# A change to a kernel

A Trainium2 kernel in raw Bass. Each change is traced through the code before it is run; then its result is given, and at the end why.

## The inputs

From the reference program:

~~~python
kernel_name = 'mk_adaln_d1_jaxref_r2_1c199f'
~~~

The reference program's inputs, by name, type and shape:

~~~text
L0_attn_x: float32 [1, 8192, 512]
L0_attn_Wq: float32 [1024, 512]
L0_attn_Wk: float32 [1024, 512]
L0_attn_Wv: float32 [1024, 512]
L0_attn_Wo: float32 [512, 1024]
L0_attn_Wg: float32 [1024, 512]
L0_attn_Wog: float32 [1024, 512]
L0_attn_Wd: float32 [16, 512]
L0_attn_bd: float32 [16]
L0_attn_norm_w: float32 [1024]
L0_ffn_W_r: float32 [512, 512]
L0_ffn_W_k: float32 [512, 512]
L0_ffn_W_v: float32 [512, 512]
L0_ffn_mu_r: float32 [512]
L0_ffn_mu_k: float32 [512]
L0_c: float32 [1, 512]
L0_wmod: float32 [512, 3072]
~~~

## The kernel

This version passes the check below. Parts that the changes do not touch are left out, as marked.

~~~python
from contextlib import ExitStack
import concourse.bass as bass
from concourse import mybir
F32 = mybir.dt.float32
F32R = mybir.dt.float32r
BF16 = mybir.dt.bfloat16
ALU = mybir.AluOpType
ACT = mybir.ActivationFunctionType
P = 128
DM = 512
HID = 1024
H = 16
DH = HID // H
TOK = 8192
CH = 128
NC = 2
T = NC * CH
NT = TOK // T
KD = DM // P
NP = HID // P
# ... lines 21 to 29 left out
def three_passes(nc, out, w_hi, w_lo, x_hi, x_lo, first, last):
    nc.tensor.matmul(out, w_hi, x_hi, start=first, stop=False)
    nc.tensor.matmul(out, w_hi, x_lo, start=False, stop=False)
    return nc.tensor.matmul(out, w_lo, x_hi, start=False, stop=last)
def prepare(nc, t, jobs, name, first=None):
# ... lines 35 to 37 left out
    before = lambda flags, n: sum(flags[:n])
    banks_before = lambda n: 4 * (n - before(is_mod, n))
    with ExitStack() as ctx:
# ... lines 41 to 48 left out
        if first:
            NV = 2 * KD + NP
# ... lines 51 to 57 left out
        def _(sp):
            for n, job in enumerate(jobs):
# ... lines 60 to 66 left out
                if n == 0 and first:
                    sp.dma_start(c_col[:, :], first["c"].rearrange("a (p t) -> (a p) t", t=KD)).then_inc(s["small"], 16)
                    sp.dma_start(wd_rows[:, :], first["wd"]).then_inc(s["small"], 16)
                    for vec, r0, rows in (("mu_r", 0, KD), ("mu_k", KD, KD), ("norm_w", 2 * KD, NP)):
# ... lines 71 to 139 left out
        def _(act):
# ... lines 141 to 144 left out
            for n, job in enumerate(jobs):
                if is_mod[n]:
                    continue
                for k, (hi, _, col_scale) in enumerate(job[2]):
                    m = banks_before(n) + k
                    bank_ready(act, n, k)
                    if col_scale is None:
                        nc.scalar.copy(hi, bank[m % NB][:, :]).then_inc(s["hi"], 1)
                    else:
                        nc.scalar.activation(hi, bank[m % NB][:, :], ACT.Copy, scale=col_scale).then_inc(s["hi"], 1)
        @block.vector
        def _(dve):
            if first:
                nc.vector.memset(t["ones"][:, :], 1.0).then_inc(s["filled"], 1)
                nc.vector.memset(t["minus_half"][:, :], -0.5)
                nc.vector.memset(t["zeros"][:, :], 0.0)
                dve.wait_ge(s["exp"], 1)
                nc.vector.tensor_scalar(silu[:, 1, :], silu[:, 0, :], 1.0, None, ALU.add).then_inc(s["one"], 1)
                dve.wait_ge(s["one"], 1)
                nc.vector.reciprocal(silu[:, 2, :], silu[:, 1, :]).then_inc(s["one"], 1)
                dve.wait_ge(s["one"], 2)
                nc.vector.tensor_tensor(t["silu_c"][:, :], c_col[:, :], silu[:, 2, :], ALU.mult).then_inc(s["silu"], 1)
                dve.wait_ge(s["masks"], 1)
                nc.vector.tensor_copy(t["after_r"][:, :], t["after"][:, :])
            steps = 0
            for n, job in enumerate(jobs):
                if is_mod[n]:
                    v, m = job[1], before(is_mod, n)
                    dve.wait_ge(s["read"], n + 1)
                    nc.vector.tensor_copy(t["mod"][:, v, :], mod_ps[m % 2][:, 0:KD]).then_inc(s["mod_out"], 1)
                    dve.wait_ge(s["mod_out"], m + 1)
                    g = t["mod"][:, v, :]
                    if v in (CA, CB):
                        nc.vector.tensor_scalar(t["ca1" if v == CA else "cb1"][:, :], g, 1.0, None, ALU.add)
                    if v in (GA, GB):
                        nc.vector.tensor_scalar(sign[:, 0, :], g, 0.0, 2.0, ALU.is_ge, ALU.mult)
                        nc.vector.scalar_tensor_tensor(out=sign[:, 1, :], in0=g, scalar=-1.0, in1=g, op0=ALU.mult,
                                                       op1=ALU.max).then_inc(s["step"], 1)
                        dve.wait_ge(s["step"], steps + 1)
                        nc.vector.tensor_scalar(sign[:, 2, :], sign[:, 1, :], 0.25, None, ALU.max)
                        nc.vector.tensor_scalar(sign[:, 3, :], sign[:, 0, :], -1.0, None, ALU.add).then_inc(s["step"], 1)
                        dve.wait_ge(s["step"], steps + 2)
                        steps += 2
                        nc.vector.tensor_tensor(t["ga" if v == GA else "gb"][:, :], sign[:, 2, :], sign[:, 3, :],
                                                ALU.mult).then_inc(s["gate"], 1)
                        dve.wait_ge(s["gate"], steps // 2)
                    continue
                for k, (hi, lo, col_scale) in enumerate(job[2]):
                    m = banks_before(n) + k
                    dve.wait_ge(s["hi"], m + 1)
                    if col_scale is None:
                        nc.vector.tensor_tensor(lo, bank[m % NB][:, :], hi.bitcast(F32),
                                                ALU.subtract).then_inc(s["lo"], 1)
                    else:
                        nc.vector.scalar_tensor_tensor(out=lo, in0=bank[m % NB][:, :], scalar=col_scale,
                                                       in1=hi.bitcast(F32), op0=ALU.mult,
                                                       op1=ALU.subtract).then_inc(s["lo"], 1)
                if n == 1 and first:
                    dve.wait_ge(s["wd"], 1)
                    wd_t = wd_ps[:, 0:KD * H].rearrange("p (k h) -> p k h", k=KD)
                    nc.vector.tensor_copy(t["wd_hi"][:, :, :], wd_t).then_inc(s["wd_hi"], 1)
                    dve.wait_ge(s["wd_hi"], 1)
                    nc.vector.tensor_tensor(t["wd_lo"][:, :, :], wd_t, t["wd_hi"][:, :, :].bitcast(F32), ALU.subtract)
                    vecs = wd_ps[:, KD * H:KD * H + NV]
                    nc.vector.tensor_copy(t["mu"][:, :, :],
                                          vecs[:, 0:2 * KD].rearrange("p (m k) -> p m k", m=2)).then_inc(s["mu"], 1)
                    nc.vector.tensor_copy(t["norm_w"][:, :], vecs[:, 2 * KD:])
                    dve.wait_ge(s["mu"], 1)
                    nc.vector.tensor_scalar(t["one_minus_mu"][:, :, :], t["mu"][:, :, :], -1.0, 1.0, ALU.mult, ALU.add)
KINDS = "gqk"
USES = [(kind, b) for b in range(4) for kind in KINDS] + [("v", 0), ("v", 1)]
USES += [(kind, b) for b in range(4, NP) for kind in KINDS] + [("v", 2), ("v", 3)]
BY_ACT = [u for u in USES if u[0] != "k"]
NU, NA = len(USES), len(BY_ACT)
def attention_pass(nc, t, W, x_v, o_v):
    with ExitStack() as ctx:
        def sb(name, shape, dt=F32):
            return ctx.enter_context(nc.sbuf_tensor(name, shape, dt))
        def ps(name, shape):
            return ctx.enter_context(nc.psum_tensor(name, shape, F32))
        x = sb("x", [P, NC, DM])
        hT = sb("hT", [P, KD, T])
        h_hi = sb("h_hi", [P, KD, T], F32R)
# ... lines 228 to 234 stand in the diff
        prob = sb("prob", [P, 4, CH])
        r_hi = sb("r_hi", [P, NC, 2, CH], F32R)
        r_lo = sb("r_lo", [P, NC, 2, CH], F32R)
        state = sb("state", [P, NP, P])
        mid = sb("mid", [P, P])
        kw = sb("kw", [P, NC, P])
        inter = sb("inter", [P, NC, P])
        gate = sb("gate", [P, 3, T])
        stats = sb("stats", [P, NC, 6])
        mv = sb("mv", [P, NC, 2])
        var_eps = sb("var_eps", [P, NC])
        rstd = sb("rstd", [P, NC])
        zt = sb("zt", [H, 5, T])
        g_raw = sb("g_raw", [P, NC * H])
        g_hi = sb("g_hi", [P, NC * H], F32R)
        g_lo = sb("g_lo", [P, NC * H], F32R)
        w_new = sb("w_new", [P, 3, NC * H])
        w_cur = sb("w_cur", [P, 3, NC, H])
        tick = sb("tick", [P, 2])
        psA = ps("psA", [P, 4, CH])
        psS = ps("psS", [P, 4, CH])
        psK = ps("psK", [P, 4, P])
        psO = ps("psO", [P, 4, P])
        psJ = [ps(f"psJ{n}", [P, 512]) for n in range(2)]
        psT = ps("psT", [P, KD, T])
        psZ = psT[0:H, 0, :]
# ... lines 261 to 267 stand in the diff
            if u < 0:
                i, u = i - 1, u + NU
                if isinstance(i, int) and i < 0:
                    return
            kind, b = USES[u]
            if kind == "k":
                hold(eng, s["k"], NP * i + b + 1)
            else:
                hold(eng, s["by_act"], NA * i + BY_ACT.index(USES[u]) + 1)
        def proj_done(i, use):
            return NU * i + USES.index(use) + 1
        def act_done(i, use):
            return NA * i + BY_ACT.index(use) + 1
        def sp_tile(sp, i, gla, proj, prep):
            j = i - 1
            if prep:
                hold(sp, s["xT"], KD * (i + 1))
                sp.dma_start(x[:, :, :], x_v[i + 1]).then_inc(s["x"], 16)
            if gla:
                for p in range(NP):
                    sp.wait_ge(s["o"], NP * j + p + 1)
                    sp.dma_start(o_v[j, :, :, p * P:(p + 1) * P], o[:, p % 2, :, :]).then_inc(store[p % 2], 16)
        @block.sync
        def _(sp):
            sp.dma_start(x[:, :, :], x_v[0]).then_inc(s["x"], 16)
            sp_tile(sp, 0, False, True, True)
            sp_tile(sp, 1, True, True, True)
            with sp.Fori(2, NT - 1) as i:
                sp_tile(sp, i, True, True, True)
            sp_tile(sp, NT - 1, True, True, False)
            sp_tile(sp, NT, True, False, False)
            for n in range(2):
                sp.wait_ge(store[n], 16 * NP // 2 * NT)
        def project(i, kind, b, pe):
            u = USES.index((kind, b))
            bank = psJ[u % 2]
            if u == 0:
                pe.wait_ge(s["h_lo"], i + 1)
            evacuated(pe, i, u - 2)
            for k in range(KD):
                if kind == "v":
                    c, half = b % 2, b // 2
                    hh, hl = (a[:, k, c * CH:(c + 1) * CH] for a in (h_hi, h_lo))
                    wh, wl = (a[:, k, half * 512:(half + 1) * 512] for a in W["v"])
                    last = three_passes(nc, bank[:, :], hh, hl, wh, wl, k == 0, k == KD - 1)
                else:
                    wh, wl = (a[:, k, b * P:(b + 1) * P] for a in W[kind])
                    last = three_passes(nc, bank[:, 0:T], wh, wl, h_hi[:, k, :], h_lo[:, k, :], k == 0, k == KD - 1)
            last.then_inc(s["proj"], 1)
        def turn_x(pe, n):
            pe.wait_ge(s["xn"], NC * (n + 1))
            hold(pe, s["hT"], KD * n)
            hold(pe, s["w_new"], n)
            for k in range(KD):
                for c in range(NC):
                    last = nc.tensor.transpose(psT[:, k, c * CH:(c + 1) * CH], x[:, c, k * P:(k + 1) * P],
                                               t["ident"][:, :])
                last.then_inc(s["xT"], 1)
        def pe_tile(pe, i, gla, proj, prep):
            j = i - 1
            for p in range(NP):
                n = NP * j + p
                if gla:
                    pe.wait_ge(s["r"], n + 1)
                    hold(pe, s["e"], n)
# ... lines 333 to 344 stand in the diff
                    for c in range(NC):
                        last = nc.tensor.transpose(psK[:, c, :], kg[:, p, c * CH:(c + 1) * CH], t["ident"][:, :])
                    last.then_inc(s["kT"], 1)
                if p == 0 and gla:
                    project(j, "v", 2, pe)
                if p > 0 and proj:
                    project(i, "g", p - 1, pe)
                if gla:
                    pe.wait_ge(s["kw"], n + 1)
                    pe.wait_ge(s["by_act"], act_done(j, ("v", 1 + 2 * (p // 4))) if p else act_done(j, ("v", 1)))
                    for c in range(NC):
                        last = nc.tensor.matmul(psK[:, 2 + c, :], kw[:, c, :], v[:, c, p * P:(p + 1) * P],
                                                start=True, stop=True)
                    last.then_inc(s["inc"], 1)
                    pe.wait_ge(s["prob"], n + 1)
                    hold(pe, s["o"], n)
                    for c in range(NC):
                        for h in range(2):
                            nc.tensor.matmul(psO[:, c, h * DH:(h + 1) * DH], prob[:, 2 * c + h, :],
                                             v[:, c, p * P + h * DH:p * P + (h + 1) * DH], start=True, stop=True)
                    nc.tensor.matmul(psO[:, 2, :], q[:, p, 0:CH], state[:, p, :], start=True,
                                     stop=True).then_inc(s["pv"], 1)
                if p == 0 and gla:
                    project(j, "v", 3, pe)
                if p > 0 and proj:
                    project(i, "q", p - 1, pe)
                    if p == 4:
                        pe.wait_ge(s["gT"], i + 1)
                    project(i, "k", p - 1, pe)
                if gla:
                    pe.wait_ge(s["mid"], n + 1)
                    nc.tensor.matmul(psO[:, 3, :], q[:, p, CH:T], mid[:, :], start=True, stop=True).then_inc(s["gla"], 1)
                if p == 1 and proj:
                    for k in range(KD):
                        last = three_passes(nc, psZ, t["wd_hi"][:, k, :], t["wd_lo"][:, k, :], h_hi[:, k, :],
                                            h_lo[:, k, :], k == 0, k == KD - 1)
                    last.then_inc(s["z"], 1)
                if p == 4 and proj:
                    for c in range(NC):
                        last = nc.tensor.transpose(psG[:, c * H:(c + 1) * H], zt[:, 4, c * CH:(c + 1) * CH],
                                                   t["ident"][0:H, 0:H])
                    last.then_inc(s["g_turned"], 1)
                if p == 5 and proj:
                    pe.wait_ge(s["g_raw"], i + 1)
                    for n3, m in enumerate(("upto", "after", "ones")):
                        last = nc.tensor.matmul(psC[:, n3 * NC * H:(n3 + 1) * NC * H], t[m][:, :], g_raw[:, :],
                                                start=True, stop=True)
                    last.then_inc(s["cum"], 1)
                if p == 4 and proj:
                    project(i, "v", 0, pe)
                    project(i, "v", 1, pe)
                if p == 6 and prep:
                    turn_x(pe, i + 1)
            if proj:
                for kind in KINDS:
                    project(i, kind, NP - 1, pe)
        @block.tensor
        def _(pe):
            turn_x(pe, 0)
            pe_tile(pe, 0, False, True, True)
            pe_tile(pe, 1, True, True, True)
            with pe.Fori(2, NT - 1) as i:
                pe_tile(pe, i, True, True, True)
            pe_tile(pe, NT - 1, True, True, False)
            pe_tile(pe, NT, True, False, False)
        def affine_h(act, n):
            hold(act, s["h_lo"], n)
            for k in range(KD):
                act.wait_ge(s["xT"], KD * n + 2 * (k // 2) + 2)
                nc.scalar.activation(hT[:, k, :], psT[:, k, :], ACT.Identity, bias=t["mod"][:, SA, k:k + 1],
                                     scale=t["ca1"][:, k:k + 1]).then_inc(s["hT"], 1)
        def copy_v(act, i, b):
            c, half = b % 2, b // 2
            act.wait_ge(s["proj"], proj_done(i, ("v", b)))
            hold(act, s["gla"], NP * (i - 1) + 4 * (half + 1))
            nc.scalar.copy(v[:, c, half * 512:(half + 1) * 512],
                           psJ[USES.index(("v", b)) % 2][:, :]).then_inc(s["by_act"], 1)
        def copy_qg(act, i, b):
            act.wait_ge(s["proj"], proj_done(i, ("g", b)))
            hold(act, s["gate2"], NP * i + b)
            nc.scalar.activation(gate[:, 0, :], psJ[USES.index(("g", b)) % 2][:, 0:T], ACT.Exp,
                                 scale=-1.0).then_inc(s["by_act"], 1)
# ... lines 427 to 438 stand in the diff
                n = NP * j + p
                if gla:
                    act.wait_ge(s["a"], n + 1)
# ... lines 442 to 450 stand in the diff
                if p > 0 and proj:
                    copy_qg(act, i, p - 1)
                if p == 2 and proj:
                    act.wait_ge(s["softin"], i + 1)
                    nc.scalar.activation(zt[:, 2, :], zt[:, 1, :], ACT.Exp).then_inc(s["e1"], 1)
                    act.wait_ge(s["e1"], i + 1)
                    nc.scalar.activation(zt[:, 3, :], zt[:, 2, :], ACT.Ln, bias=1.0).then_inc(s["l"], 1)
                if p == 4 and proj:
                    copy_v(act, i, 0)
                    copy_v(act, i, 1)
                if p == 6 and proj:
                    act.wait_ge(s["cum"], i + 1)
                    hold(act, s["cur"], i)
                    nc.scalar.activation(w_new[:, :, :], psC.rearrange("p (a b) -> p a b", a=3),
                                         ACT.Exp).then_inc(s["w_new"], 1)
                if p == 6 and prep:
                    affine_h(act, i + 1)
# ... lines 468 to 474 stand in the diff
            act.wait_ge(s["zero"], 1)
            act_tile(act, 0, False, True, True)
            act_tile(act, 1, True, True, True)
            with act.Fori(2, NT - 1) as i:
                act_tile(act, i, True, True, True)
            act_tile(act, NT - 1, True, True, False)
            act_tile(act, NT, True, False, False)
        def norm_stats(dve, n):
            dve.wait_ge(s["x"], 16 * (n + 1))
            for c in range(NC):
                last = nc.vector.bn_stats(stats[:, c, :], x[:, c, :])
            last.then_inc(s["stats"], 1)
            dve.wait_ge(s["stats"], n + 1)
            nc.vector.memset(tick[:, 0:1], 0.0)
            for c in range(NC):
                last = nc.vector.bn_aggr(mv[:, c, :], stats[:, c, :])
            last.then_inc(s["mv"], 1)
            dve.wait_ge(s["mv"], n + 1)
            nc.vector.tensor_scalar(var_eps[:, :], mv[:, :, 1], LN_EPS, None, ALU.add).then_inc(s["var_eps"], 1)
        def norm_x(dve, n):
            dve.wait_ge(s["rstd"], n + 1)
            for c in range(NC):
                nc.vector.tensor_scalar(x[:, c, :], x[:, c, :], mv[:, c, 0:1], rstd[:, c:c + 1], ALU.subtract,
                                        ALU.mult).then_inc(s["xn"], 1)
        def split_h(dve, i):
            dve.wait_ge(s["hT"], KD * (i + 1))
            hold(dve, s["proj"], NU * i)
            nc.vector.tensor_copy(h_hi[:, :, :], hT[:, :, :]).then_inc(s["h_hi"], 1)
            dve.wait_ge(s["h_hi"], i + 1)
            nc.vector.tensor_tensor(h_lo[:, :, :], hT[:, :, :], h_hi[:, :, :].bitcast(F32),
                                    ALU.subtract).then_inc(s["h_lo"], 1)
        def gate_start(dve, i, b):
            dve.wait_ge(s["by_act"], act_done(i, ("g", b)))
            nc.vector.tensor_scalar(gate[:, 1, :], gate[:, 0, :], 1.0, None, ALU.add).then_inc(s["gate1"], 1)
            dve.wait_ge(s["gate1"], NP * i + b + 1)
            nc.vector.reciprocal(gate[:, 2, :], gate[:, 1, :]).then_inc(s["gate2"], 1)
        def gate_end(dve, i, b):
            dve.wait_ge(s["gate2"], NP * i + b + 1)
            dve.wait_ge(s["proj"], proj_done(i, ("k", b)))
# ... lines 514 to 519 stand in the diff
                n = NP * j + p
                if gla:
                    if p == 0:
                        dve.wait_ge(s["cur"], i)
                    dve.wait_ge(s["kT"], n + 1)
                    hold(dve, s["inc"], n)
                    nc.vector.tensor_tensor(
                        kw[:, :, :].rearrange("p c (h d) -> p c h d", h=2),
                        psK[:, 0:2, :].rearrange("p c (h d) -> p c h d", h=2),
                        w_cur[:, 1, :, 2 * p:2 * p + 2].unsqueeze(3).to_broadcast([P, NC, 2, DH]),
                        ALU.mult).then_inc(s["kw"], 1)
                    dve.wait_ge(s["mask"], n + 1)
                    dve.wait_ge(s["score"], n + 1)
                    hold(dve, s["pv"], n)
                    nc.vector.tensor_tensor(prob[:, :, :], decay[:, :, :], psS[:, :, :], ALU.mult).then_inc(s["prob"], 1)
                    dve.wait_ge(s["inc"], n + 1)
                    hold(dve, s["gla"], n)
                    for h in range(2):
                        r = slice(h * DH, (h + 1) * DH)
                        last = nc.vector.scalar_tensor_tensor(
# ... lines 540 to 545 stand in the diff
                    dve.wait_ge(s["mid"], n + 1)
                    dve.wait_ge(s["pv"], n + 1)
                    for h in range(2):
                        r = slice(h * DH, (h + 1) * DH)
                        last = nc.vector.scalar_tensor_tensor(
                            out=state[r, p, r], in0=mid[r, r], scalar=w_cur[r, 2, 1, 2 * p + h:2 * p + h + 1],
                            in1=psK[r, 3, r], op0=ALU.mult, op1=ALU.add)
                    last.then_inc(s["state"], 1)
                if p == 0 and proj:
                    split_h(dve, i)
                if p == 2 and proj:
                    dve.wait_ge(s["z"], i + 1)
                    nc.vector.tensor_scalar(zt[:, 0, :], psZ, t["bd"][:, 0:1], None, ALU.add).then_inc(s["zb"], 1)
                    dve.wait_ge(s["zb"], i + 1)
                    nc.vector.scalar_tensor_tensor(out=zt[:, 1, :], in0=zt[:, 0, :], scalar=-1.0, in1=zt[:, 0, :],
                                                   op0=ALU.mult, op1=ALU.min).then_inc(s["softin"], 1)
                if p == 3 and proj:
                    dve.wait_ge(s["l"], i + 1)
                    nc.vector.scalar_tensor_tensor(out=zt[:, 1, :], in0=zt[:, 0, :], scalar=0.0, in1=zt[:, 3, :],
                                                   op0=ALU.max, op1=ALU.add).then_inc(s["soft"], 1)
                    dve.wait_ge(s["soft"], i + 1)
                    nc.vector.tensor_scalar(zt[:, 4, :], zt[:, 1, :], -1.0, None, ALU.mult).then_inc(s["gT"], 1)
                if p == 5 and proj:
                    dve.wait_ge(s["g_turned"], i + 1)
                    nc.vector.tensor_copy(g_raw[:, :], psG).then_inc(s["g_raw"], 1)
                if p == 7 and proj:
                    hold(dve, s["r"], NP * i if gla else 0)
                    dve.wait_ge(s["g_raw"], i + 1)
                    nc.vector.tensor_copy(g_hi[:, :], g_raw[:, :]).then_inc(s["g_hi"], 1)
                    dve.wait_ge(s["g_hi"], i + 1)
                    nc.vector.tensor_tensor(g_lo[:, :], g_raw[:, :], g_hi[:, :].bitcast(F32),
                                            ALU.subtract).then_inc(s["g"], 1)
                if p == 4 and prep:
                    norm_stats(dve, i + 1)
                if p == 5 and prep:
                    norm_x(dve, i + 1)
                if p > 0 and proj:
                    gate_end(dve, i, p - 1)
                if gla:
                    dve.wait_ge(s["gla"], n + 1)
                    nc.vector.tensor_tensor(
                        inter[:, :, :].rearrange("p c (h d) -> p c h d", h=2),
                        psO[:, 2:4, :].rearrange("p c (h d) -> p c h d", h=2),
                        w_cur[:, 0, :, 2 * p:2 * p + 2].unsqueeze(3).to_broadcast([P, NC, 2, DH]),
                        ALU.mult).then_inc(s["inter"], 1)
                    dve.wait_ge(s["inter"], n + 1)
                    hold(dve, store[p % 2], 16 * (NP // 2 * j + p // 2))
                    nc.vector.tensor_tensor(o[:, p % 2, :, :], inter[:, :, :], psO[:, 0:2, :], ALU.add).then_inc(s["o"], 1)
            if proj:
                dve.wait_ge(s["w_new"], i + 1)
                nc.vector.tensor_copy(w_cur[:, :, :, :].rearrange("p a c h -> p (a c h)"),
# ... lines 597 to 607 stand in the diff
            dve_tile(dve, 0, False, True, True)
            dve_tile(dve, 1, True, True, True)
            with dve.Fori(2, NT - 1) as i:
                dve_tile(dve, i, True, True, True)
            dve_tile(dve, NT - 1, True, True, False)
            dve_tile(dve, NT, True, False, False)
        def rsqrt(pool, n):
            pool.wait_ge(s["var_eps"], n + 1)
            nc.gpsimd.tensor_tensor(rstd[:, :], var_eps[:, :], t["minus_half"][:, 0:NC], ALU.pow).then_inc(s["rstd"], 1)
        def spread_g(pool, i, p):
            if p == 0:
                pool.wait_ge(s["g"], i + 1)
            hold(pool, s["a"], NP * i + p)
            for dst, g in ((r_hi, g_hi), (r_lo, g_lo)):
                gg = g[:, :].bitcast(F32).rearrange("p (c h) -> p c h", c=NC)[:, :, 2 * p:2 * p + 2]
                last = nc.gpsimd.tensor_tensor(dst[:, :, :, :], gg.unsqueeze(3).to_broadcast([P, NC, 2, CH]),
# ... lines 624 to 629 stand in the diff
                if gla:
                    pool.wait_ge(s["e"], NP * j + p + 1)
                    nc.gpsimd.tensor_tensor(tick[:, 1:2], t["zeros"][:, :], t["zeros"][:, :],
                                            ALU.mult)
                    nc.gpsimd.affine_select(out=decay[:, :, :], in_=decay[:, :, :], compare_op=ALU.is_ge, fill=0.0,
# ... lines 635 to 646 stand in the diff
            pool_tile(pool, 0, False, True, True)
            pool_tile(pool, 1, True, True, True)
            with pool.Fori(2, NT - 1) as i:
                pool_tile(pool, i, True, True, True)
            pool_tile(pool, NT - 1, True, True, False)
            pool_tile(pool, NT, True, False, False)
def output_pass(nc, t, W, x_v, o_v, out_v):
    with ExitStack() as ctx:
        def sb(name, shape, dt=F32):
            return ctx.enter_context(nc.sbuf_tensor(name, shape, dt))
        def ps(name, shape):
            return ctx.enter_context(nc.psum_tensor(name, shape, F32))
        xn = sb("xn", [P, NC, DM])
        hT = sb("hT2", [P, KD, T])
        h_hi = sb("h_hi2", [P, KD, T], F32R)
        h_lo = sb("h_lo2", [P, KD, T], F32R)
        o = sb("o_rows", [P, NC, HID])
        og = sb("og", [P, 2, 512])
        z_hi = sb("z_hi", [P, NP, T], F32R)
        z_lo = sb("z_lo", [P, NP, T], F32R)
        x1 = sb("x1", [P, NC, DM])
        x1_old = sb("x1_old", [P, NC, DM])
        x2n = sb("x2n", [P, NC, DM])
        h2 = sb("h2", [P, KD, T + 1])
        mix = sb("mix", [P, KD, T])
        prev = sb("prev", [P, KD, T])
        ra_hi = sb("ra_hi", [P, KD, T], F32R)
        ra_lo = sb("ra_lo", [P, KD, T], F32R)
        xk_hi = sb("xk_hi", [P, KD, T], F32R)
        xk_lo = sb("xk_lo", [P, KD, T], F32R)
        r = sb("r_gate", [P, NC, DM])
        relu = sb("relu", [P, 2, 2, T])
        ss = sb("ss", [P, NC])
        stats = sb("stats2", [P, 2, NC, 6])
        mv = sb("mv2", [P, 2, NC, 2])
        var_eps = sb("var_eps2", [P, 3, NC])
        rstd = sb("rstd2", [P, 3, NC])
        tick = sb("tick2", [P, 1])
        psT = ps("psT2", [P, KD, T])
        psG = [ps(f"psG{n}", [P, 512]) for n in range(2)]
        psR = [ps(f"psR{n}", [P, 512]) for n in range(2)]
        psW = [ps(f"psW{n}", [P, 512]) for n in range(2)]
        psZ = psG + psR
        psK = psW + psG
        s = signals(nc, ctx, "b", "xa xb ol st1 mv1 ve1 rstd1 xn xT hT h_hi h_lo og sg sq ve3 rstd3 z tz zh zl wo x1 "
                 "st2 mv2 ve2 rstd2 xn2 xT2 h2 prev mixr xr_hi xr prevk mixk xk_hi xk last rr rs kt relu k2 ka_hi ka "
                 "kv fin1 fin keep store zero")
        block = ctx.enter_context(nc.Block())
        def sp_tile(sp, i, att, ffn, prep):
            j = i - 1
            if prep:
                sp.wait_ge(s["xT"], KD * (i + 1))
                sp.dma_start(xn[:, :, :], x_v[i + 1]).then_inc(s["xa"], 16)
            if att:
                hold(sp, s["keep"], i)
                sp.dma_start(x1[:, :, :], x_v[i]).then_inc(s["xb"], 16)
            if prep:
                sp.wait_ge(s["tz"], 4 * (i + 1))
                sp.dma_start(o[:, :, :], o_v[i + 1]).then_inc(s["ol"], 16)
            if ffn:
                for c in range(NC):
                    sp.wait_ge(s["fin"], NC * j + c + 1)
                    sp.dma_start(out_v[j, :, c, :], r[:, c, :]).then_inc(s["store"], 16)
        @block.sync
        def _(sp):
            sp.dma_start(xn[:, :, :], x_v[0]).then_inc(s["xa"], 16)
            sp.dma_start(o[:, :, :], o_v[0]).then_inc(s["ol"], 16)
            sp_tile(sp, 0, True, False, True)
            sp_tile(sp, 1, True, True, True)
            with sp.Fori(2, NT - 1) as i:
                sp_tile(sp, i, True, True, True)
            sp_tile(sp, NT - 1, True, True, False)
            sp_tile(sp, NT, False, True, False)
            sp.wait_ge(s["store"], 16 * NC * NT)
        def turn(pe, src, sem):
            for k in range(KD):
                for c in range(NC):
                    last = nc.tensor.transpose(psT[:, k, c * CH:(c + 1) * CH], src[:, c, k * P:(k + 1) * P],
                                               t["ident"][:, :])
                last.then_inc(sem, 1)
        def rows_product(bank, a_hi, a_lo, w, c, half, blocks, ready=()):
            for k in range(blocks):
# ... lines 729 to 731 left out
                ah, al = (a[:, k, c * CH:(c + 1) * CH] for a in (a_hi, a_lo))
                wh, wl = (a[:, k, half * 512:(half + 1) * 512] for a in w)
                last = three_passes(nc, bank[:, :], ah, al, wh, wl, k == 0, k == blocks - 1)
            return last
        def pe_tile(pe, i, att, ffn, prep):
# ... lines 737 to 750 left out
            if att:
                for n in range(4):
# ... lines 753 to 758 left out
                    for b in range(4):
                        last = nc.tensor.transpose(psZ[n][:, b * CH:(b + 1) * CH],
# ... lines 761 to 763 left out
                for c in range(NC):
                    ready = [(4 * half, pe, s["zl"], 4 * i + 2 * c + half + 1) for half in range(2)]
                    rows_product(psW[c], z_hi, z_lo, W["o"], c, 0, NP, ready).then_inc(s["wo"], 1)
# ... lines 767 to 777 left out
            if ffn:
# ... lines 779 to 781 left out
                for n in range(KD):
                    for k in range(KD):
                        wh, wl = (a[:, k, n * P:(n + 1) * P] for a in W["k2"])
                        last = three_passes(nc, psK[n][:, 0:T], wh, wl, xk_hi[:, k, :], xk_lo[:, k, :], k == 0,
# ... lines 786 to 807 left out
        def act_tile(act, i, att, ffn, prep):
            j = i - 1
            def copy_z(n):
                c, half = n // 2, n % 2
                act.wait_ge(s["tz"], 4 * i + n + 1)
                nc.scalar.copy(z_hi[:, 4 * half:4 * half + 4, c * CH:(c + 1) * CH],
# ... lines 814 to 831 left out
            if ffn:
                hold(act, s["last"], j + 1)
                for k in range(KD):
                    act.wait_ge(s["xT2"], KD * j + 2 * (k // 2) + 2)
                    nc.scalar.activation(h2[:, k, 1:T + 1], psT[:, k, :], ACT.Identity, bias=t["mod"][:, SB, k:k + 1],
# ... lines 837 to 847 left out
            if ffn:
                for n in range(KD):
                    act.wait_ge(s["kt"], KD * j + n + 1)
                    hold(act, s["ka"], KD * j + n - 1 if n else KD * j)
                    nc.scalar.activation(relu[:, n % 2, 0, :], psK[n][:, 0:T], ACT.Relu).then_inc(s["relu"], 1)
# ... lines 853 to 857 left out
        def _(act):
            affine_h(act, 0, range(KD))
            act.wait_ge(s["zero"], 1)
# ... lines 861 to 877 left out
        def split_h(dve, n):
# ... lines 879 to 882 left out
            nc.vector.tensor_tensor(h_lo[:, :, :], hT[:, :, :], h_hi[:, :, :].bitcast(F32),
                                    ALU.subtract).then_inc(s["h_lo"], 1)
        def norm_first(dve, n):
            dve.wait_ge(s["rstd1"], n + 1)
            for c in range(NC):
                nc.vector.tensor_scalar(xn[:, c, :], xn[:, c, :], mv[:, 0, c, 0:1], rstd[:, 0, c:c + 1], ALU.subtract,
                                        ALU.mult).then_inc(s["xn"], 1)
        def norm_second(dve, n):
            dve.wait_ge(s["rstd2"], n + 1)
            hold(dve, s["xT2"], KD * n)
            for c in range(NC):
                nc.vector.tensor_scalar(x2n[:, c, :], x1[:, c, :], mv[:, 1, c, 0:1], rstd[:, 1, c:c + 1],
                                        ALU.subtract, ALU.mult).then_inc(s["xn2"], 1)
        def shift_mix(dve, j, m, hi, lo, s_prev, s_mix, s_hi, s_lo):
            for k in range(KD):
                last = nc.vector.tensor_scalar(prev[:, k, :], h2[:, k, 0:T], t["one_minus_mu"][:, m, k:k + 1], None,
# ... lines 899 to 901 left out
            for k in range(KD):
                last = nc.vector.scalar_tensor_tensor(out=mix[:, k, :], in0=h2[:, k, 1:T + 1],
# ... lines 904 to 909 left out
            nc.vector.tensor_tensor(lo[:, :, :], mix[:, :, :], hi[:, :, :].bitcast(F32), ALU.subtract).then_inc(s_lo, 1)
        def dve_tile(dve, i, att, ffn, prep):
# ... lines 912 to 915 left out
            if att:
# ... lines 917 to 925 left out
                for n in range(4):
                    c, half = n // 2, n % 2
                    dve.wait_ge(s["zh"], 4 * i + n + 1)
                    d = (slice(None), slice(4 * half, 4 * half + 4), slice(c * CH, (c + 1) * CH))
                    nc.vector.tensor_tensor(z_lo[d], psZ[n][:, :].rearrange("p (b t) -> p b t", b=4),
                                            z_hi[d].bitcast(F32), ALU.subtract).then_inc(s["zl"], 1)
            if ffn:
# ... lines 933 to 939 left out
                nc.vector.tensor_copy(h2[:, :, 0:1], h2[:, :, T:T + 1]).then_inc(s["last"], 1)
# ... lines 941 to 951 left out
            if ffn:
                dve.wait_ge(s["rr"], NC * (j + 1))
                for n in range(KD):
# ... lines 955 to 957 left out
                    nc.vector.tensor_tensor(ra_lo[:, n, :], relu[:, n % 2, 1, :], ra_hi[:, n, :].bitcast(F32),
                                            ALU.subtract).then_inc(s["ka"], 1)
# ... lines 960 to 973 left out
        def _(dve):
            nc.vector.memset(h2[:, :, 0:1], 0.0).then_inc(s["zero"], 1)
            dve.wait_ge(s["zero"], 1)
# ... lines 977 to 1005 left out
def adaln_gla_block(nc, x, wq, wk, wv, wo, wg, wog, wd, bd, norm_w, w_r, w_k, w_v, mu_r, mu_k, c, wmod, out):
    o_rows = nc.dram_tensor("o_rows_dram", (TOK, HID), F32).ap()
    x_v = x.rearrange("a (i c p) d -> (a i) p c d", c=NC, p=CH)
    out_v = out.rearrange("a (i c p) d -> (a i) p c d", c=NC, p=CH)
    o_v = o_rows.rearrange("(i c p) d -> i p c d", c=NC, p=CH)
    with ExitStack() as ctx:
        t = {}
        for name, shape, dt in (
            ("ones", [P, P], F32), ("ident", [P, P], F32), ("upto", [P, P], F32), ("after", [P, P], F32),
            ("after_r", [P, P], F32R), ("zeros", [P, 1], F32), ("minus_half", [P, 4], F32), ("bd", [H, 1], F32),
            ("mu", [P, 2, KD], F32), ("one_minus_mu", [P, 2, KD], F32), ("norm_w", [P, NP], F32),
# ... lines 1017 to 1027 left out
        with ExitStack() as first:
            W = {name: pair(first, name, KD, HID) for name in "qgkv"}
            jobs = []
            for name, w in (("q", wq), ("g", wg), ("k", wk), ("v", wv)):
                for n in range(2):
                    cols = [(*(a[:, k, n * 512:(n + 1) * 512] for a in W[name]), None) for k in range(KD)]
                    jobs.append((rows(w, n), None, cols))
# ... lines 1035 to 1037 left out
        with ExitStack() as second:
            W = {"og": pair(second, "og", KD, HID), "o": pair(second, "o", NP, DM)}
# ... lines 1040 to 1042 left out
            for n in range(2):
                cols = [(*(a[:, k, n * 512:(n + 1) * 512] for a in W["og"]), None) for k in range(KD)]
                jobs.append((rows(wog, n), None, cols))
            for n in range(2):
                cols = [(*(a[:, 4 * n + k, :] for a in W["o"]), t["norm_w"][:, 4 * n + k:4 * n + k + 1])
                        for k in range(4)]
                jobs.append((wo.rearrange("(r p) (n d) -> n p r d", p=P, n=2)[n], t["ga"], cols))
            for name, w, scale in (("r", w_r, None), ("k2", w_k, None), ("v2", w_v, t["gb"])):
                cols = [(*(a[:, k, :] for a in W[name]), None) for k in range(KD)]
                jobs.append((rows(w, 0), scale, cols))
# ... lines 1053 to 1073 left out
~~~

## The check

Each version is built for the chip and then run in the instruction-level simulator with its race detector on. The run must end, and the outputs must be finite and agree with the reference within bounds. A version can fail by a data race, a semaphore race, a deadlock, NaN or inf, wrong values, a read of memory that it has not written, or a refusal by the build. The simulator fills memory that was never written with NaN and refuses most reads of bytes that still belong to an earlier tile.

## Change 1, to the kernel above

~~~diff
--- before.py
+++ after.py
@@ -228,7 +228,10 @@
         h_lo = sb("h_lo", [P, KD, T], F32R)
         q = sb("q", [P, NP, T])
         kg = sb("kg", [P, NP, T])
-        kpad = sb("kpad", [P, 2, T])
+        k_hi = sb("k_hi", [P, T], F32R)
+        k_lo = sb("k_lo", [P, T], F32R)
+        q_hi = sb("q_hi", [P, NC, 2, CH], F32R)
+        q_lo = sb("q_lo", [P, NC, 2, CH], F32R)
         v = sb("v", [P, NC, HID])
         o = sb("o", [P, 2, NC, P])
         decay = sb("decay", [P, 4, CH])
@@ -261,7 +264,7 @@
         psG = psT[:, 1, 0:NC * H]
         psC = psT[:, 1, NC * H:4 * NC * H]
         s = signals(nc, ctx, "a", "x stats mv var_eps rstd xn xT hT h_hi h_lo z zb softin e1 l soft gT g_turned g_raw cum w_new g_hi g cur "
-                 "proj by_act k gate1 gate2 r a e mask kpad score prob kT kw inc mid state pv gla inter o zero")
+                 "proj by_act k gate1 gate2 r a e mask kq_hi k_lo q_lo score prob kT kw inc mid state pv gla inter o zero")
         store = [ctx.enter_context(nc.semaphore(f"a_store{n}")) for n in range(2)]
         block = ctx.enter_context(nc.Block())
         def evacuated(eng, i, u):
@@ -333,12 +336,13 @@
                     nc.tensor.matmul(psA[:, :, :], t["after_r"][:, :], r_hi[:, :, :, :], start=True, stop=False)
                     nc.tensor.matmul(psA[:, :, :], t["after_r"][:, :], r_lo[:, :, :, :], start=False,
                                      stop=True).then_inc(s["a"], 1)
-                    pe.wait_ge(s["kpad"], n + 1)
+                    pe.wait_ge(s["k_lo"], n + 1)
+                    pe.wait_ge(s["q_lo"], n + 1)
                     hold(pe, s["prob"], n)
                     for c in range(NC):
-                        for h in range(2):
-                            last = nc.tensor.matmul(psS[:, 2 * c + h, :], kpad[:, h, c * CH:(c + 1) * CH],
-                                                    q[:, p, c * CH:(c + 1) * CH], start=True, stop=True)
+                        cols = slice(c * CH, (c + 1) * CH)
+                        last = three_passes(nc, psS[:, 2 * c:2 * c + 2, :], k_hi[:, cols], k_lo[:, cols],
+                                            q_hi[:, c, :, :], q_lo[:, c, :, :], True, True)
                     last.then_inc(s["score"], 1)
                     hold(pe, s["mid"], n)
                     hold(pe, s["state"], n)
@@ -427,12 +431,16 @@
             act.wait_ge(s["proj"], proj_done(i, ("q", b)))
             hold(act, s["gla"], NP * (i - 1) + b + 1)
             nc.scalar.copy(q[:, b, :], psJ[USES.index(("q", b)) % 2][:, 0:T]).then_inc(s["by_act"], 1)
-        def pad_k(act, i, p):
+        def round_pair(act, i, p):
             n = NP * i + p
             hold(act, s["k"], n + 1)
+            act.wait_ge(s["by_act"], act_done(i, ("q", p)))
             hold(act, s["score"], n)
-            nc.scalar.copy(kpad[0:DH, 0, :], kg[0:DH, p, :])
-            nc.scalar.copy(kpad[DH:P, 1, :], kg[DH:P, p, :]).then_inc(s["kpad"], 1)
+            nc.scalar.copy(k_hi[:, :], kg[:, p, :])
+            for h in range(2):
+                r = slice(h * DH, (h + 1) * DH)
+                last = nc.scalar.copy(q_hi[r, :, h, :], q[r, p, :].rearrange("p (c t) -> p c t", c=NC))
+            last.then_inc(s["kq_hi"], 1)
         def act_tile(act, i, gla, proj, prep):
             j = i - 1
             for p in range(NP):
@@ -442,9 +450,9 @@
                     hold(act, s["prob"], n)
                     nc.scalar.activation(decay[:, :, :], psA[:, :, :], ACT.Exp).then_inc(s["e"], 1)
                     if p + 1 < NP:
-                        pad_k(act, j, p + 1)
+                        round_pair(act, j, p + 1)
                     elif proj:
-                        pad_k(act, i, 0)
+                        round_pair(act, i, 0)
                 if p == 0 and gla:
                     copy_v(act, j, 2)
                     copy_v(act, j, 3)
@@ -468,7 +476,7 @@
             if proj:
                 copy_qg(act, i, NP - 1)
                 if not gla:
-                    pad_k(act, i, 0)
+                    round_pair(act, i, 0)
         @block.scalar
         def _(act):
             affine_h(act, 0)
@@ -514,6 +522,9 @@
             hold(dve, s["gla"], NP * (i - 1) + b + 1)
             nc.vector.tensor_tensor(kg[:, b, :], psJ[USES.index(("k", b)) % 2][:, 0:T], gate[:, 2, :],
                                     ALU.mult).then_inc(s["k"], 1)
+        def rest_k(dve, i, p):
+            dve.wait_ge(s["kq_hi"], NP * i + p + 1)
+            nc.vector.tensor_tensor(k_lo[:, :], kg[:, p, :], k_hi[:, :].bitcast(F32), ALU.subtract).then_inc(s["k_lo"], 1)
         def dve_tile(dve, i, gla, proj, prep):
             j = i - 1
             for p in range(NP):
@@ -540,6 +551,10 @@
                             out=mid[r, r], in0=state[r, p, r], scalar=w_cur[r, 2, 0, 2 * p + h:2 * p + h + 1],
                             in1=psK[r, 2, r], op0=ALU.mult, op1=ALU.add)
                     last.then_inc(s["mid"], 1)
+                    if p + 1 < NP:
+                        rest_k(dve, j, p + 1)
+                    elif proj:
+                        rest_k(dve, i, 0)
                 if p > 0 and proj:
                     gate_start(dve, i, p - 1)
                 if gla:
@@ -597,11 +612,14 @@
                                       w_new[:, :, :].rearrange("p a b -> p (a b)")).then_inc(s["cur"], 1)
                 gate_start(dve, i, NP - 1)
                 gate_end(dve, i, NP - 1)
+                if not gla:
+                    rest_k(dve, i, 0)
         @block.vector
         def _(dve):
             nc.vector.memset(state[:, :, :], 0.0)
             nc.vector.memset(mid[:, :], 0.0)
-            nc.vector.memset(kpad[:, :, :], 0.0).then_inc(s["zero"], 1)
+            nc.vector.memset(q_lo[:, :, :, :], 0.0)
+            nc.vector.memset(q_hi[:, :, :, :], 0.0).then_inc(s["zero"], 1)
             dve.wait_ge(s["zero"], 1)
             norm_stats(dve, 0)
             norm_x(dve, 0)
@@ -624,6 +642,13 @@
                                                t["upto"][:, :].unsqueeze(1).unsqueeze(1).to_broadcast([P, NC, 2, CH]),
                                                ALU.mult)
             last.then_inc(s["r"], 1)
+        def rest_q(pool, i, p):
+            pool.wait_ge(s["kq_hi"], NP * i + p + 1)
+            for h in range(2):
+                r = slice(h * DH, (h + 1) * DH)
+                last = nc.gpsimd.tensor_tensor(q_lo[r, :, h, :], q[r, p, :].rearrange("p (c t) -> p c t", c=NC),
+                                               q_hi[r, :, h, :].bitcast(F32), ALU.subtract)
+            last.then_inc(s["q_lo"], 1)
         def pool_tile(pool, i, gla, proj, prep):
             j = i - 1
             for p in range(NP):
@@ -635,12 +660,15 @@
                                             base=0, pattern=[[0, 4], [1, CH]], channel_multiplier=-1).then_inc(s["mask"], 1)
                     if p + 1 < NP:
                         spread_g(pool, j, p + 1)
+                        rest_q(pool, j, p + 1)
                     elif proj:
                         spread_g(pool, i, 0)
+                        rest_q(pool, i, 0)
                 if p == 4 and prep:
                     rsqrt(pool, i + 1)
             if proj and not gla:
                 spread_g(pool, i, 0)
+                rest_q(pool, i, 0)
         @block.gpsimd
         def _(pool):
             rsqrt(pool, 0)
~~~

### Trace

1. The hunks in order.
- Buffers: `kpad` (2 KiB per partition) goes; `k_hi`, `k_lo` (1 KiB each) and `q_hi`, `q_lo` (2 KiB each) arrive, all F32R.
- Semaphores: `kpad` becomes `kq_hi k_lo q_lo`.
- PE: the score waits on `k_lo` and `q_lo`; four fp32 matmuls become two `three_passes` into `psS[:, 2c:2c+2, :]`.
- ACT: `pad_k` becomes `round_pair`, three copies, with a wait on `by_act`; its three call sites are renamed.
- DVE: `rest_k` is added after `mid` and at the end of tile 0; the memset of `kpad` becomes memsets of `q_lo` and `q_hi`.
- Pool: `rest_q` is added after each `spread_g`.

2. Space. The four weight pairs take 8 * 4 * 1024 * 4 = 131072 bytes. The pass's own buffers: x, hT, h_hi, h_lo 16384; q, kg, v 24576; o, decay, prob, r_hi, r_lo 10240; state 4096; mid, kw, inter 2560; gate 3072; zt 5120; the small ones about 1240. That is 67288; the new four add 6144, giving 73432. The shared constants are five of 512 plus wd and small vectors, about 3300, though lines 1017 to 1027 are left out. The sum is near 207800 bytes against about 208 KiB. About 5 KiB remains; per-tensor padding of a few bytes does not use that. Nothing printed overflows.

3. Is the product the same? For c, `k_hi[:, cols]` is stationary [128, 128] and `q_hi[:, c, :, :]` is [128, 2, 128], so the output is [128, 2, 128], 256 columns. Head h of q sits only on partitions `h*64..h*64+63`; the rest is zero. So column block 2c+h holds head h only, as the padded k gave before. The index order 2c+h matches `prob[:, 2 * c + h, :]`. The value is preserved up to the dropped lo*lo term.

4. Start flags. `psS` is 4 * 128 * 4 = 2048 bytes, one bank. The c=1 chain opens with `first=True` and clears the bits of the whole bank. The Trainium skill's PSUM page says that only bits are cleared, not data, and the c=0 chain has already ended, so its sums stay. Closed.

5. Who writes the zeros? DVE memsets `q_lo`, then `q_hi` with `zero` on the last. ACT waits `zero >= 1` before `act_tile(act, 0, ...)`, so `q_hi` is written later. Pool writes `q_lo` only after `kq_hi`, which follows that wait; PE reads both behind `q_lo`. No byte of the four is read unwritten: `k_hi` and `k_lo` are written whole.

6. Does ACT read q safely? `round_pair` reads `q[r, p, :]`, which ACT itself wrote. The new `act.wait_ge(s["by_act"], act_done(i, ("q", p)))` covers it. For tile i, p=0, the index of ("q", 0) in BY_ACT is 1, so the value is NA*i+2. In a full tile this call is at p=7, and `copy_qg(act, i, 0)` ran at p=1. The copies are issued in BY_ACT order, v0 and v1 after b=3 included, so the count names the right copy. In tile 0 the call follows `copy_qg(act, 0, 7)`. No self-wait on a later instruction exists.

7. Can `round_pair` n overwrite halves still in use? It holds `score >= n`, so PE has finished score n-1. That score waited `k_lo >= n` and `q_lo >= n`, hence DVE and Pool have finished reading `k_hi` and `q_hi` of n-1. `rest_k` n and `rest_q` n start after `kq_hi >= n+1`, thus also after score n-1, so the lo halves are free too. Closed in both directions.

8. Increments on the last instruction. `kq_hi` rides on the third ACT copy; the skill's pages give ScalarE a strict FIFO. `q_lo` rides on the second Pool operation, whose halves belong to different cores. The GPSIMD page says that completion needs all eight cores, and each core takes instructions in turn, so the first half is done as well. The two operations touch disjoint partitions.

9. May q or kg be overwritten early? `copy_qg` and `gate_end` of the next tile hold `gla >= NP*(i-1)+b+1`. `gla` n follows score n on PE, which followed `q_lo` and `k_lo`. Closed for the new Pool and DVE reads.

10. Deadlock, middle trip p=3, n=8j+3. DVE does kw, prob, mid, then waits `kq_hi >= n+2`. ACT reaches `round_pair(j, 4)` after decay n and needs `score >= n+1`, which PE issued before kw's kT. ACT's leftovers from p=2 need proj of b=1, gate2 and `softin`, all supplied by DVE by p=2. Nothing asks for a DVE operation after this `rest_k`. PE needs `k_lo >= n+2` only at the next p. Pool needs `kq_hi >= n+2` after `spread_g`, whose `a` is there.

11. Last p=7: ACT runs `affine_h(i+1)` at p=6 first; it needs `xT` from `turn_x`, behind `xn` (DVE p=5), `w_new` (ACT earlier) and gla of p=6, for which mid of p=6 precedes that trip's `rest_k`. Then `round_pair(i, 0)` needs k(i,0), made at p=1. Pool waits for `g`, which DVE signals after `rest_k(i, 0)`; that call needs only ACT, so no cycle. Tile NT, with proj false, skips all three calls at p=7. In tile 0 all three are called once at the end, so counts agree: n=0 gives 1 on each.

12. Operands. DVE subtracts two SBUF inputs starting at partition 0, so no differing quadrants. Pool's views stay in SBUF, each with equal start partitions 0 or 64, and `spread_g` already writes F32R from Pool. Matmul operands are F32R on both sides. The direct memset into F32R is the one new operand form; the Trainium skill does not say whether it is taken, so it stays a residual risk.

13. Weighing. No race, cycle or wrong index was found. The riskiest access is ACT's rewrite of `q_hi` and `k_hi` while DVE and Pool read them; `hold(act, s["score"], n)`, with PE's waits on `k_lo` and `q_lo`, closes it. The remaining doubt is a build refusal over the F32R memset or the tight space. The forecast is a pass.

Verdict before the run: it passes the check (chance of passing: 73 in 100).

### Result

The version was refused by the build.

~~~text
AssertionError: memset: ap has dtype dt.float32r, which MEMSET cannot write (the compiler back end fails NEFF generation with NCC_IXCG864, an ISA check); memset a float32 bitcast of the access pattern instead, ap.bitcast(dt.float32), which fills it with the constant's float32 bits (a float32r matmul truncates the low 12 mantissa bits of whatever the tile holds)
  line 1099, in kernel: adaln_gla_block(nc, *args, out)
  line 1065, in adaln_gla_block: attention_pass(nc, t, W, x_v, o_v)
  line 617, in attention_pass: @block.vector
  line 621, in _: nc.vector.memset(q_lo[:, :, :, :], 0.0)
~~~

## Trying a fix

Step 12 left this as its residual risk. The build refuses `memset` on dt.float32r (NCC_IXCG864), at line 621 on `q_lo`. `q_hi` is F32R too, so its `memset` on the next line would be refused next. Both need the float32 bitcast that the message names; zero keeps its bits.

~~~diff
--- before.py
+++ after.py
@@ -619,6 +619,6 @@
             nc.vector.memset(state[:, :, :], 0.0)
             nc.vector.memset(mid[:, :], 0.0)
-            nc.vector.memset(q_lo[:, :, :, :], 0.0)
-            nc.vector.memset(q_hi[:, :, :, :], 0.0).then_inc(s["zero"], 1)
+            nc.vector.memset(q_lo[:, :, :, :].bitcast(F32), 0.0)
+            nc.vector.memset(q_hi[:, :, :, :].bitcast(F32), 0.0).then_inc(s["zero"], 1)
             dve.wait_ge(s["zero"], 1)
             norm_stats(dve, 0)
~~~

Both memsets now write float32 zeros over the same bytes, and `zero` still rides on the last one, so order and counts stay. Space and semaphores do not change, and the buffers were allocated before the refusal. The Pool block comes later in the build, so `rest_q` has not yet been tried; its F32R output has the form `spread_g` already uses. A hidden race or cycle remains possible, but the waits close on reading. A pass is likely. Chance of passing: 88 in 100.

The patched version failed with a data race.

~~~text
RaceCondition: Serialization hazard (Pool instruction with Q7 core 4 reading SBUF partitions 64-79 then Pool instruction with Q7 core 0 reading SBUF partitions 64-79): the earlier instruction is Pool instruction #13 and engine Pool is only synchronized with Pool instructions through #11 when the current instruction issues; two Q7 cores both reading, or both writing, the same 16 SBUF partitions at the same time can corrupt data and hang the Pool engine (seen on trn2 hardware). Make the Pool engine wait for the earlier instruction's completion before it issues the current one.
Earlier instruction:
I-5143 :  PL TensorTensor out=[dt.float32r@r_lo_set:[[512, 128], [1, 512]]] in=[dt.float32@g_lo_set:[[32, 128], [16, 2], [1, 2], [0, 128]], dt.float32@c_upto_set:[[128, 128], [0, 2], [0, 2], [1, 128]]] op=AluOpType.mult  update:S[a_r]++1
Current instruction:
[cut]
~~~

### A second try, on top of the first

The `memset` refusal is gone; a Pool hazard it hid now shows. #13 is the `r_lo` multiply of `spread_g`, over 128 partitions, so core 4 reads 64-79. The current instruction is cut; likely it is the `h = 1` subtraction of `rest_q`, whose slice `r` starts at 64. Cores count from that start, so core 0 reads 64-79. `rest_q` waits only for `kq_hi`, which covers Pool through #11. After the second subtraction the slip recurs: the next Pool operation starts at partition 0, and core 4 takes 64-79 beside core 0. This repair waits for `r` before the halves and for `q_lo` after them. Both waits inside `rest_q` serve every call, with no increment added. The two halves share no partition.

~~~diff
--- before.py
+++ after.py
@@ -645,4 +645,5 @@
         def rest_q(pool, i, p):
             pool.wait_ge(s["kq_hi"], NP * i + p + 1)
+            pool.wait_ge(s["r"], NP * i + p + 1)
             for h in range(2):
                 r = slice(h * DH, (h + 1) * DH)
@@ -650,4 +651,5 @@
                                                q_hi[r, :, h, :].bitcast(F32), ALU.subtract)
             last.then_inc(s["q_lo"], 1)
+            pool.wait_ge(s["q_lo"], NP * i + p + 1)
         def pool_tile(pool, i, gla, proj, prep):
             j = i - 1
~~~

`spread_g` always runs just before `rest_q` with the same arguments, so `r` reaches the awaited count; `q_lo` does too, from the subtraction just issued. Both waits are on Pool's own earlier work, so they add no cycle, and later increments are ordered after them. Full-width work is now fenced on both sides of the `h = 1` subtraction. What remains is a later race or a value error that this stop still hides; the order on the other engines reads as closed. Chance of passing: 88 in 100.

The patched version passed the check.

The pass bears out both causes; the patched version was not run on a chip. The message is cut before it shows the current instruction, but among the printed Pool operations of `attention_pass` only the `h = 1` subtraction of `rest_q` starts at partition 64 and so puts core 0 on 64-79. The first try's sentence that "the waits close on reading" was false: no wait that covers Pool's own earlier operation stood between `spread_g` and that subtraction, nor between it and the next full-width Pool operation. The patch cures both faults and keeps the change. It gives up overlap between Pool's own instructions. The wait on `r` could stand just before the second half, since the first half uses the same cores as `spread_g` on its partitions. No run tested the two waits apart, so neither is proven alone.

## Why change 1 failed

Two faults stood in the change. The first is decided by the build's rule, given in its message, that MEMSET cannot write float32r. Before the change `kpad` took the default `F32`, as `state` and `mid` still do.

The second is a rule of Pool. The Trainium skill's GPSIMD page says that consecutive Pool instructions are not a barrier between the cores: each core goes on to the next instruction as soon as its own share is done. Before the change every compute operation printed in Pool's part of `attention_pass` started at partition 0, so each core kept to its own partitions. `rest_q` brought in operands that start at partition 64, between full-width operations. Waiting for Pool's own completion on both sides keeps the two mappings apart.

On a chip. The build refuses this version, so no program exists and nothing reaches a chip.

The trace in hindsight. Step 12 met the memset and left it as "a residual risk"; step 13 named a refusal over it and still forecast a pass. The printed code gave a hint: every other memset shown goes to a float32 buffer, and the shared F32R constant `after_r` is filled by `nc.vector.tensor_copy(t["after_r"][:, :], t["after"][:, :])`. The hint alone does not prove the rule. Step 12 is also false in calling the memset "the one new operand form": Pool operands that start at partition 64 are new in this pass as well.

Step 8 is false in saying that the two Pool halves "belong to different cores". The operations starting at 0 and at 64 both use cores 0 to 3. Its conclusion about the increment stands, since each core takes the halves in turn and the increment is on the second. The wrong count hid the second fault, however: nothing in the trace compared the upper half with the full-width Pool operations beside it. Step 13's "No race" is therefore false.

Step 10 is loose where it says that DVE supplies all of ACT's leftovers: `proj` is signalled by PE in `project`, and only `gate2` and `softin` come from DVE. The byte sums of step 2 recount correctly.

To carry over. When a buffer turns from float32 into float32r, check its memset apart from the copies and matmuls: zeros go in through a float32 bitcast. When a Pool operation starts above partition 0, count its cores from that start, and compare them with the Pool operations before and after it.
